# A change to a kernel

A Trainium2 kernel in raw Bass. Each change is traced through the code before it is run; then its result is given, and at the end why.

## The inputs

From the reference program:

~~~python
kernel_name = 'mk_gnn_resnorm_d2_gnn_r8_2656a6'
~~~

The reference program's inputs, by name, type and shape:

~~~text
x: float32 [12500, 32]
src: int32 [200000]
dst: int32 [200000]
edge_attr_3: float32 [200000, 3]
edge_weight: float32 [200000]
L1_gnn_w1: float32 [1, 64]
L1_gnn_b1: float32 [64]
L1_gnn_w2: float32 [64, 384]
L1_gnn_b2: float32 [384]
~~~

## The kernel

This version passes the check below. Parts that the changes do not touch are left out, as marked.

~~~python
import math
from contextlib import ExitStack
import concourse.bass as bass
from concourse import mybir
F32 = mybir.dt.float32
BF16 = mybir.dt.bfloat16
I32 = mybir.dt.int32
ALU = mybir.AluOpType
ACT = mybir.ActivationFunctionType
AX = mybir.AxisListType
P = 128
E = 200000
N = 12500
D = 32
MUL = 8
H = 64
RD = 6 * MUL * MUL
T = 16
COLS = 1568
BATCHES = COLS // T
PAIRS = BATCHES // 2
NPP = 98
SG = 4
GROUPS = T // SG
NC = 7
CHUNKS = NPP // NC
LAG = 3
BEFORE_ADDS = 4
SENTINEL = P * NPP
EPS = 1e-5
SPARE = P * NPP + 1
RC = NPP
LAST = P - 1
E_REST = E - LAST * COLS
N_REST = N - LAST * NPP
C_SS = 0.25
C_SV = 0.25
C_VS = math.sqrt(3.0) / (4.0 * math.sqrt(2.0))
# ... lines 39 to 41 left out
STEPS = {"layer0": 40, "chunks": 18, "layer1": 14}
class Steps:
    def __init__(self, eng, sem, base=0):
        self.eng, self.sem, self.base, self.n = eng, sem, base, 0
    def mark(self, ins):
        ins.then_inc(self.sem, 1)
        self.n += 1
    def settle(self):
        self.eng.wait_ge(self.sem, self.base + self.n)
def build_program(nc, x, src, dst, edge_attr, edge_weight, w1, b1, w2, b2, out):
    with ExitStack() as ctx:
        def sb(name, shape, dt=F32):
            return ctx.enter_context(nc.sbuf_tensor(name, shape, dt))
        def sem(name):
            return ctx.enter_context(nc.semaphore(name))
        def pair(name):
            return [sem(f"{name}_{k}") for k in range(2)]
        def dram(name, shape):
            return nc.dram_tensor(name, shape, F32, kind="Internal").ap()
# ... lines 61 to 72 left out
        unit = sb("unit", [P, COLS, 3])
        inv_len = sb("inv_len", [P, COLS])
        w_sb = sb("w_sb", [P, COLS])
        x_sb = sb("x_sb", [P, NPP, D])
        x1_sb = sb("x1_sb", [P, NPP, D])
        ident = sb("ident", [P, P])
        node_i = sb("node_i", [P, NPP], I32)
# ... lines 80 to 97 left out
        wc = sb("wc", [P, RD])
# ... lines 99 to 104 left out
        terms = [sb(f"terms{k}", [P, D, T + 1]) for k in range(2)]
        masks = [sb(f"masks{k}", [P, D, T + 1]) for k in range(2)]
        runs = [sb(f"runs{k}", [P, D, T + 1]) for k in range(2)]
        runs_t = [sb(f"runs_t{k}", [P, T, D]) for k in range(2)]
        frame = [sb(f"frame{k}", [P, T, 3, 3]) for k in range(2)]
        hot_p = [sb(f"hot_p{k}", [P, T, P], BF16) for k in range(2)]
        hot_j = [sb(f"hot_j{k}", [P, T, NPP], BF16) for k in range(2)]
        f_along = [sb(f"f_along{k}", [P, T, 2, MUL]) for k in range(2)]
        f_across = [sb(f"f_across{k}", [P, T, 2, 2, MUL]) for k in range(2)]
        hid = [sb(f"hid{k}", [P, T * P]) for k in range(2)]
        halves = [sb(f"halves{k}", [P, SG, D, MUL]) for k in range(2)]
        pos_c = [sb(f"pos_c{k}", [P, NC], I32) for k in range(2)]
        ngot = [sb(f"ngot{k}", [P, NC, D]) for k in range(2)]
        nout = [sb(f"nout{k}", [P, NC, D]) for k in range(2)]
# ... lines 119 to 143 left out
        prod = [sb(f"prod{k}", [P, SG, D, 2 * MUL]) for k in range(2)]
        sq = prod[0][:, :, :, :].rearrange("p a b c -> p (a b c)")
        part = sb("part", [P, 3, T, 3, MUL])
        back = sb("back", [P, 3, T, 3, MUL])
# ... lines 148 to 153 left out
        ps_r = ctx.enter_context(nc.psum_tensor("ps_r", [P, 2, 3, 512], F32))
        ps_m = ctx.enter_context(nc.psum_tensor("ps_m", [P, 2, 512], F32))
# ... lines 156 to 181 left out
        frame_stored = pair("frame_stored")
# ... lines 183 to 185 left out
        scanned = sem("scanned")
        runs_turned = sem("runs_turned")
        runs_stored = pair("runs_stored")
# ... lines 189 to 193 left out
        rotated_in = sem("rotated_in")
        turned_copied = sem("turned_copied")
        radial_ready = sem("radial_ready")
        multiplied = sem("multiplied")
        halves_ready = sem("halves_ready")
        summed = sem("summed")
        m0_copied = sem("m0_copied")
        masks2_ready = sem("masks2_ready")
        back_ready = sem("back_ready")
        rotated_out = sem("rotated_out")
        back_step = sem("back_step")
        carried = sem("carried")
        pos_ready = [sem(f"pos_ready{k}") for k in range(2)]
        tail_ready = [sem(f"tail_ready{k}") for k in range(2)]
# ... lines 208 to 236 left out
        def unsorted(eng):
            eng.wait_ge(flag_ready, 1)
            return eng.value_load(flag[0:1, 0:1], min_val=0, max_val=E) > 0
        def spread(ap, axis, n):
            a = ap.unsqueeze(axis)
            shape = list(a.shape)
            shape[axis] = n
            return a.to_broadcast(shape)
# ... lines 245 to 250 left out
        frame_rows = frame_d
        run_rows = [r.rearrange("(p t) f -> p (t f)", p=P) for r in (run1_d, run2_d)]
        x1_rows = x1_d.rearrange("(p j) f -> p (j f)", p=P)
        @block.sync
        def _(sp):
# ... lines 256 to 290 left out
            def layer0(i):
                for k in range(2):
                    b = 2 * i + k
                    sp.wait_ge(frame_ready, b + 1)
                    sp.dma_start(frame_rows[:, bass.ds(b * (T * 9), T * 9)],
                                 frame[k][:, :, :, :].rearrange("p t c a -> p (t c a)")
                                 ).then_inc(frame_stored[k], 16)
                    sp.wait_ge(runs_turned, b + 1)
                    sp.dma_start(run_rows[0][:, bass.ds(b * (T * D), T * D)],
                                 runs_t[k][:, :, :].rearrange("p t f -> p (t f)")
                                 ).then_inc(runs_stored[k], 16)
            with sp.Fori(0, PAIRS) as i:
                layer0(i)
            def nodes0(i):
                for k in range(2):
                    c = 2 * i + k
                    sp.wait_ge(nout_ready[0], c + 1)
                    sp.dma_start(x1_rows[:, bass.ds(c * (NC * D), NC * D)],
                                 nout[k][:, :, :].rearrange("p j f -> p (j f)")
                                 ).then_inc(nout_stored[0][k], 16)
            with sp.Fori(0, CHUNKS // 2) as i:
                nodes0(i)
            def layer1(i, first):
                for k in range(2):
                    b = 2 * i + k
                    if not first:
                        sp.wait_ge(radial_ready, GROUPS * (b - 1))
                        sp.wait_ge(back_ready, b - 1)
                    else:
                        sp.wait_ge(w_stored[0], 16 * 7)
                        sp.wait_ge(w_stored[1], 16 * 6)
                        sp.wait_ge(frame_stored[k], 16 * PAIRS)
                    sp.dma_start(hid[k][0:H, :],
                                 weight_t[bass.ds(b * T, T), :].rearrange("t p -> (t p)").partition_broadcast(H)
                                 ).then_inc(hid_loaded[k], 16)
                    sp.dma_start(frame[k][:, :, :, :].rearrange("p t c a -> p (t c a)"),
                                 frame_rows[:, bass.ds(b * (T * 9), T * 9)]).then_inc(frame_loaded[k], 16)
                    if not first:
                        store_runs2(b - 2, k)
            def store_runs2(b, k):
                sp.wait_ge(runs_turned, BATCHES + b + 1)
                sp.dma_start(run_rows[1][:, bass.ds(b * (T * D), T * D)],
                             runs_t[k][:, :, :].rearrange("p t f -> p (t f)")).then_inc(runs_stored[k], 16)
            layer1(0, True)
            with sp.Fori(1, PAIRS) as i:
                layer1(i, False)
            store_runs2(BATCHES - 2, 0)
            store_runs2(BATCHES - 1, 1)
            out_rows = out.rearrange("n f -> (n f)")[0:LAST * NPP * D].rearrange("(p j) -> p j", p=LAST)
            def nodes1(i):
                for k in range(2):
                    c = 2 * i + k
                    sp.wait_ge(nout_ready[1], c + 1)
                    for lo, hi in ((0, 112), (112, LAST)):
                        sp.dma_start(out_rows[lo:hi, bass.ds(c * (NC * D), NC * D)],
                                     nout[k][lo:hi, :, :].rearrange("p j f -> p (j f)")
                                     ).then_inc(nout_stored[1][k], 16)
# ... lines 348 to 355 left out
        def _(pool):
# ... lines 357 to 398 left out
            def runs_in_dram(layer):
                pool.wait_ge(runs_stored[0], 16 * PAIRS * (layer + 1))
                pool.wait_ge(runs_stored[1], 16 * PAIRS * (layer + 1))
            def nodes_in_dram():
                pool.wait_ge(nout_stored[0][0], 16 * (CHUNKS // 2))
                pool.wait_ge(nout_stored[0][1], 16 * (CHUNKS // 2))
            def nodes(i, layer, table, first):
                for k in range(2):
                    c = 2 * i + k
                    pool.wait_ge(pos_ready[layer], c + 1)
                    if not first:
                        pool.wait_ge(ngot_used[layer], c - 1)
                    pool.sem_inc(pool_go, 1)
                    for j in range(NC):
                        pool.indirect_dma_start(ngot[k][:, j, :], None, table,
                                                bass.IndirectOffsetOnAxis(ap=pos_c[k][:, j:j + 1], axis=0)
                                                ).then_inc(ngot_landed[layer][k], 16)
            runs_in_dram(0)
            nodes(0, 0, run1_d, True)
            with pool.Fori(1, CHUNKS // 2) as i:
                nodes(i, 0, run1_d, False)
            def add_axes(b, k):
                pool.wait_ge(back_ready, b + 1)
                pool.tensor_tensor(back[:, 0], back[:, 0], back[:, 1], ALU.add).then_inc(back_step, 1)
                if not isinstance(b, int) or b > 1:
                    pool.wait_ge(scanned, BATCHES + b - 1)
                pool.wait_ge(back_step, b + 1)
                pool.tensor_tensor(terms[k][:, MUL:D, 1:T + 1].rearrange("p (u i) t -> p t i u", i=3),
                                   back[:, 0], back[:, 2], ALU.add).then_inc(rotated_out, 1)
            def layer1(i, rounds):
                for k in range(2):
                    b = 2 * i + k
                    pool.wait_ge(idx_ready, BATCHES + b + 1)
                    if rounds > 0:
                        pool.wait_ge(rotated_in, b - 1)
                        pool.wait_ge(f0_copied, b - 1)
                    pool.sem_inc(pool_go, 1)
                    for t in range(T):
                        pool.indirect_dma_start(got[k][:, t, :], None, x1_d,
                                                bass.IndirectOffsetOnAxis(ap=idx[k][:, t:t + 1], axis=0)
                                                ).then_inc(got2_landed[k], 16)
                        if t == BEFORE_ADDS and 2 * rounds + k >= LAG:
                            add_axes(b - LAG, (k + LAG) % 2)
            nodes_in_dram()
            layer1(0, 0)
            layer1(1, 1)
            with pool.Fori(2, PAIRS) as i:
                layer1(i, 2)
            for b in range(BATCHES - LAG, BATCHES):
                add_axes(b, b % 2)
            runs_in_dram(1)
            nodes(0, 1, run2_d, True)
            with pool.Fori(1, CHUNKS // 2) as i:
                nodes(i, 1, run2_d, False)
        @block.scalar
        def _(act):
            for c in range((COLS + P - 1) // P):
                w = min(P, COLS - c * P)
                act.wait_ge(w_turned, c + 1)
                if c >= 2:
                    act.wait_ge(w_stored[c % 2], 16 * (c // 2))
                act.copy(wt_out[c % 2][0:w, :], ps_m[0:w, c % 2, 0:P]).then_inc(w_copied, 1)
            def spread_masks(b, k, done):
                act.copy(masks[k][:, :, 1:T + 1],
                         spread(same[:, bass.ds(b * T, T)], 1, D)).then_inc(done, 1)
            def turn_runs(k, done):
                act.copy(runs_t[k][:, :, :], runs[k][:, :, 1:T + 1].rearrange("p f t -> p t f")
                         ).then_inc(done, 1)
            def take_terms(i, k):
                act.wait_ge(got1_landed[k], 16 * T * (i + 1))
                act.copy(terms[k][:, :, 1:T + 1], got[k][:, :, :].rearrange("p t f -> p f t")
                         ).then_inc(terms1_ready, 1)
# ... lines 471 to 486 left out
            for k in range(2):
                act.wait_ge(scanned, k + 1)
                turn_runs(k, runs_turned)
            with act.Fori(1, PAIRS) as i:
                layer0(i)
            def nodes(layer):
                with act.Fori(0, CHUNKS // 2) as i:
                    for k in range(2):
                        c = 2 * i + k
                        act.wait_ge(var_ready[layer], c + 1)
                        act.activation(sdev[k][:, :], var[k][:, :], ACT.Sqrt).then_inc(sdev_ready[layer], 1)
            nodes(0)
            def scalars_and_masks(b, k):
                act.wait_ge(summed, GROUPS * (b + 1))
                if not isinstance(b, int) or b > 1:
                    act.wait_ge(scanned, BATCHES + b - 1)
                act.copy(terms[k][:, 0:MUL, 1:T + 1],
                         ps_m[:, k, :].rearrange("p (t o) -> p o t", o=D)[:, 0:MUL, :]).then_inc(m0_copied, 1)
                spread_masks(b, k, masks2_ready)
            def carry_and_turn(b, k, stores):
                act.wait_ge(scanned, BATCHES + b + 1)
                act.copy(terms[1 - k][:, :, 0:1], runs[k][:, :, T:T + 1]).then_inc(carried, 1)
                act.wait_ge(runs_stored[k], 16 * (PAIRS + stores))
                turn_runs(k, runs_turned)
            def layer1(i, first):
                for k in range(2):
                    b = 2 * i + k
                    act.wait_ge(hid_loaded[k], 16 * (i + 1))
                    act.activation(hid[k][0:H, :], hid[k][0:H, :], ACT.Relu, bias=b1_col[:, :],
                                   scale=w1_col[:, :]).then_inc(hid_ready, 1)
                    if not first:
                        carry_and_turn(b - 2, k, i - 1)
                    act.wait_ge(got2_landed[k], 16 * T * (i + 1))
                    if not first:
                        act.wait_ge(multiplied, GROUPS * (b - 1))
                    act.copy(f_along[k][:, :, 0, :], got[k][:, :, 0:MUL]).then_inc(f0_copied, 1)
                    act.copy(idx[k][:, :], src_all[:, bass.ds((b + 2) * T, T)]).then_inc(idx_ready, 1)
                    act.wait_ge(rotated_in, b + 1)
                    act.copy(f_across[k][:, :, 1, 0, :], f_across[k][:, :, 0, 1, :]).then_inc(turned_copied, 1)
                    act.activation(f_across[k][:, :, 1, 1, :], f_across[k][:, :, 0, 0, :], ACT.Copy,
                                   scale=-1.0).then_inc(turned_copied, 1)
                    if not (first and k == 0):
                        scalars_and_masks(b - 1, 1 - k)
            act.wait_ge(loaded_net, 64)
            layer1(0, True)
            with act.Fori(1, PAIRS) as i:
                layer1(i, False)
            carry_and_turn(BATCHES - 2, 0, PAIRS - 1)
            scalars_and_masks(BATCHES - 1, 1)
            carry_and_turn(BATCHES - 1, 1, PAIRS - 1)
            nodes(1)
        @block.tensor
        def _(pe):
            pe.wait_ge(worse_ready, 1)
            pe.matmul(ps_m[0:1, 0, 0:1], worse[:, :], ones[:, 0:1], start=True, stop=True).then_inc(worse_summed, 1)
            pe.wait_ge(loaded_w, 48)
            pe.wait_ge(consts_made, 5)
            with pe.If(unsorted(pe)):
                pe.wait_ge(u_hot, 1)
                pe.matmul(ps_r[:, 0, 0, 0:NPP], hot_p[1][:, 0, :], hot_p[1][:, 0, 0:NPP], start=True, stop=False,
                          skip_group_check=True).then_inc(u_hot_free, 1)
                with pe.Fori(0, BATCHES) as b:
                    pe.wait_ge(u_hot, b + 2)
                    for t in range(T):
                        mm = pe.matmul(ps_r[:, 0, 0, 0:NPP], hot_p[0][:, t, :], hot_j[0][:, t, :], start=False,
                                       stop=False, skip_group_check=True)
                    mm.then_inc(u_hot_free, 1)
                pe.matmul(ps_r[:, 0, 0, 0:NPP], hot_p[1][:, 0, :], hot_p[1][:, 0, 0:NPP], start=False, stop=True,
                          skip_group_check=True).then_inc(u_hot_free, 1)
                pe.wait_ge(u_local, 1)
                pe.matmul(ps_r[:, 1, 0, 0:1], before_p[:, :], tail[:, 0:1], start=True, stop=True).then_inc(u_base, 1)
# ... lines 558 to 583 left out
            pe.matmul(ps_r[:, 1, 0, 0:1], before_p[:, :], upto[:, NPP - 1:NPP], start=True, stop=True
                      ).then_inc(base_ready, 1)
            def nodes(i, layer, first):
                for k in range(2):
                    c = 2 * i + k
                    pe.wait_ge(pick_ready[layer], c + 1)
                    if not first:
                        pe.wait_ge(ngot_used[layer], c - 1)
                    for j in range(NC):
                        mm = pe.matmul(ps_m[:, k, j * D:(j + 1) * D], pick[k][:, j, :], tail[:, :],
                                       start=True, stop=True)
                    mm.then_inc(carry_ready[layer], 1)
            pe.wait_ge(tail_ready[0], 1)
            nodes(0, 0, True)
            with pe.Fori(1, CHUNKS // 2) as i:
                nodes(i, 0, False)
            def add_halves(b, k, g, free):
                pe.wait_ge(halves_ready, GROUPS * b + g + 1)
                if free is not None:
                    pe.wait_ge(free[0], free[1])
                    pe.wait_ge(free[2], free[3])
                for v in range(MUL):
                    mm = pe.matmul(ps_m[:, k, g * SG * D:(g + 1) * SG * D], ident[:, :],
                                   halves[g % 2][:, :, :, v].rearrange("p t o -> p (t o)"),
                                   start=(v == 0), stop=(v == MUL - 1))
                mm.then_inc(summed, 1)
            def layer1(i, first):
                for k in range(2):
                    b = 2 * i + k
                    pe.wait_ge(hid_ready, b + 1)
                    for g in range(GROUPS):
                        if not (first and k == 0 and g < 2):
                            pe.wait_ge(multiplied, GROUPS * b + g - 1)
                        for t in range(SG):
                            col = (g * SG + t) * P
                            h = hid[k][:, col:col + P]
                            pe.matmul(ps_r[:, g % 2, t // 2, 256 * (t % 2):256 * (t % 2) + 256], h,
                                      wc[:, 0:256], start=True, stop=True)
                            mm = pe.matmul(ps_r[:, g % 2, 2, 128 * t:128 * t + 128], h, wc[:, 256:384],
                                           start=True, stop=True)
                        mm.then_inc(radial_ready, 1)
                        if g >= 2:
                            add_halves(b, k, g - 2, (back_ready, b - 1, m0_copied, b - 1)
                                       if g == 2 and not first else None)
                        elif not (first and k == 0):
                            add_halves(b - 1, 1 - k, GROUPS - 2 + g, None)
            pe.wait_ge(wc_ready, 1)
            pe.wait_ge(ngot_used[0], CHUNKS)
            layer1(0, True)
            with pe.Fori(1, PAIRS) as i:
                layer1(i, False)
            add_halves(BATCHES - 1, 1, GROUPS - 2, None)
            add_halves(BATCHES - 1, 1, GROUPS - 1, None)
            pe.wait_ge(tail_ready[1], 1)
            nodes(0, 1, True)
            with pe.Fori(1, CHUNKS // 2) as i:
                nodes(i, 1, False)
        @block.vector
        def _(dve):
            s = Steps(dve, dve_step)
            def copy_idx(b, k, to=idx):
                dve.tensor_scalar(to[k][:, :], src_all[:, bass.ds(b * T, T)], 0.0, None, ALU.add).then_inc(idx_ready, 1)
            dve.memset(dst_i[96:P, E_REST:COLS], SENTINEL).then_inc(pads_set, 1)
            dve.memset(next_i[:, :], SENTINEL + 1).then_inc(pads_set, 1)
            dve.memset(src_all[96:P, E_REST:COLS], 0).then_inc(pads_set, 1)
            dve.memset(unit[96:P, E_REST:COLS, :], 1.0).then_inc(pads_set, 1)
            dve.memset(w_sb[96:P, E_REST:COLS], 0.0).then_inc(pads_set, 1)
            dve.memset(x_sb[96:P, N_REST:NPP, :], 0.0).then_inc(pads_set, 1)
            dve.memset(w2_sb[H:P, :], 0.0).then_inc(pads_set, 1)
            s.mark(dve.memset(ones[:, :], 1.0))
# ... lines 654 to 700 left out
                def count_batch(b):
                    dve.wait_ge(u_hot_free, b + 1)
                    make_hot(b, 0).then_inc(u_hot, 1)
# ... lines 704 to 855 left out
            def scan(b, k):
                s.mark(dve.tensor_copy(terms[k][:, :, 0:1], runs[1 - k][:, :, T:T + 1]))
                s.settle()
                scan_terms(k)
            def scan_terms(k):
                dve.tensor_tensor_scan(runs[k][:, :, :].rearrange("p f t -> p (f t)"),
                                       masks[k][:, :, :].rearrange("p f t -> p (f t)"),
                                       terms[k][:, :, :].rearrange("p f t -> p (f t)"),
                                       0.0, ALU.mult, ALU.add).then_inc(scanned, 1)
            def layer0(i, first):
                for k in range(2):
# ... lines 867 to 870 left out
                    if not first:
                        dve.wait_ge(frame_stored[k], 16 * i)
                    make_frame(b, k)
                    if not (first and k == 0):
                        dve.wait_ge(scanned, b)
                    dve.wait_ge(terms1_ready, b + 1)
                    dve.wait_ge(masks1_ready, b + 1)
                    if not first:
                        dve.wait_ge(runs_turned, b - 1)
                    scan(b, k)
                    if not first:
                        dve.wait_ge(got1_landed[k], 16 * T * (i + 1))
                        copy_idx(b + 2, k)
            def loop(body, count):
                s.base, s.n = s.base + s.n, 0
                body(0, True)
                start = s.base + s.n
                per = STEPS[body.__name__]
                with dve.Fori(1, count) as i:
                    s.base, s.n = start + (i - 1) * per, 0
                    body(i, False)
                    assert s.n == per, (body.__name__, s.n)
                s.base, s.n = start + (count - 1) * per, 0
            loop(layer0, PAIRS)
            dve.wait_ge(hot_counted, BATCHES)
            s.mark(dve.tensor_copy(deg[:, :], ps_r[:, 0, 0, 0:NPP]))
            s.settle()
# ... lines 898 to 924 left out
            def nodes(layer):
                weight = (inv_deg, has_edge)[layer]
                old = (x_sb, x1_sb)[layer]
                def copy_pos(c, k):
                    dve.tensor_scalar(pos_c[k][:, :], pos[:, bass.ds(c * NC, NC)], 0.0, None, ALU.add).then_inc(pos_ready[layer], 1)
                def chunks(i, first):
                    for k in range(2):
                        c = 2 * i + k
                        cut = bass.ds(c * NC, NC)
                        dve.tensor_tensor(pick[k][:, :, :], spread(first_node[:, :], 1, NC),
                                          spread(goes_on_j[:, cut], 2, P), ALU.is_equal
                                          ).then_inc(pick_ready[layer], 1)
                        dve.wait_ge(ngot_landed[layer][k], 16 * NC * (i + 1))
                        copy_pos(c + 2, k)
                        dve.wait_ge(carry_ready[layer], c + 1)
                        if not first:
                            dve.wait_ge(nout_stored[layer][k], (16, 32)[layer] * i)
                        o = nout[k][:, :, :]
                        dve.tensor_tensor(o, ngot[k][:, :, :],
                                          ps_m[:, k, 0:NC * D].rearrange("p (j f) -> p j f", f=D), ALU.add
                                          ).then_inc(ngot_used[layer], 1)
                        dve.wait_ge(ngot_used[layer], c + 1)
                        s.mark(dve.tensor_tensor(o, o, spread(weight[:, cut], 2, D), ALU.mult))
                        s.settle()
                        s.mark(dve.tensor_tensor(o, o, old[:, cut, :], ALU.add))
                        s.settle()
                        s.mark(dve.tensor_reduce(mean[:, :], o, AX.X, ALU.add))
                        s.settle()
                        s.mark(dve.tensor_scalar(mean[:, :], mean[:, :], -1.0 / D, None, ALU.mult))
                        s.settle()
                        s.mark(dve.tensor_tensor(o, o, spread(mean[:, :], 2, D), ALU.add))
                        s.settle()
                        s.mark(dve.tensor_tensor(nsq[:, :, :], o, o, ALU.mult))
                        s.settle()
                        s.mark(dve.tensor_reduce(var[k][:, :], nsq[:, :, :], AX.X, ALU.add))
                        s.settle()
                        dve.tensor_scalar(var[k][:, :], var[k][:, :], 1.0 / D, EPS, ALU.mult, ALU.add
                                          ).then_inc(var_ready[layer], 1)
                        dve.wait_ge(sdev_ready[layer], c + 1)
                        s.mark(dve.reciprocal(rstd[:, :], sdev[k][:, :]))
                        s.settle()
                        s.mark(dve.tensor_tensor(o, o, spread(rstd[:, :], 2, D), ALU.mult))
                        s.settle()
                        dve.tensor_scalar(x1_sb[:, cut, :], o, 0.0, None, ALU.add).then_inc(nout_ready[layer], 1)
                dve.wait_ge(scanned, BATCHES * (layer + 1))
                dve.tensor_copy(tail[:, :], runs[1][:, :, T]).then_inc(tail_ready[layer], 1)
                for k in range(2):
                    copy_pos(k, k)
                loop(chunks, CHUNKS // 2)
# ... lines 974 to 976 left out
            s.mark(dve.memset(terms[0][:, :, 0:1], 0.0))
            s.settle()
            def turn_back(b, k):
                dve.wait_ge(m0_copied, b + 1)
                dve.wait_ge(summed, GROUPS * (b + 1))
                if not isinstance(b, int) or b > 0:
                    dve.wait_ge(rotated_out, b)
                m = ps_m[:, k, :].rearrange("p (t o) -> p t o", o=D)
                for a in range(3):
                    ins = dve.tensor_tensor(back[:, a], spread(m[:, :, MUL * (a + 1):MUL * (a + 2)], 2, 3),
                                            spread(frame[k][:, :, :, a], 3, MUL), ALU.mult)
                    if a < 2:
                        s.mark(ins)
                ins.then_inc(back_ready, 1)
            def halve(b, g, first):
                q = g % 2
                dve.wait_ge(multiplied, GROUPS * b + g + 1)
                if not first:
                    dve.wait_ge(summed, GROUPS * b + g - 1)
                dve.tensor_tensor(halves[q][:, :, :, :], prod[q][:, :, :, 0:MUL], prod[q][:, :, :, MUL:2 * MUL],
                                  ALU.add).then_inc(halves_ready, 1)
            def scan2(b, k):
                dve.wait_ge(rotated_out, b + 1)
                dve.wait_ge(masks2_ready, b + 1)
                if not isinstance(b, int) or b > 0:
                    dve.wait_ge(carried, b)
                dve.wait_ge(runs_turned, BATCHES + b - 1)
                scan_terms(k)
            def layer1(i, first):
                for k in range(2):
                    b = 2 * i + k
                    dve.wait_ge(got2_landed[k], 16 * T * (i + 1))
                    dve.wait_ge(frame_loaded[k], 16 * (i + 1))
                    f1 = got[k][:, :, MUL:D].rearrange("p t (v c) -> p t v c", c=3)
                    for c in range(3):
                        s.mark(dve.tensor_tensor(part[:, c], spread(f1[:, :, :, c], 2, 3),
                                                 spread(frame[k][:, :, c, :], 3, MUL), ALU.mult))
                    if not (first and k == 0):
                        halve(b - 1, GROUPS - 1, False)
                    s.settle()
                    s.mark(dve.tensor_tensor(part[:, 0], part[:, 0], part[:, 1], ALU.add))
                    s.settle()
                    s.mark(dve.tensor_tensor(f_along[k][:, :, 1, :], part[:, 0, :, 0, :], part[:, 2, :, 0, :], ALU.add))
                    dve.tensor_tensor(f_across[k][:, :, 0, :, :], part[:, 0, :, 1:3, :], part[:, 2, :, 1:3, :],
                                      ALU.add).then_inc(rotated_in, 1)
                    dve.wait_ge(f0_copied, b + 1)
                    dve.wait_ge(rotated_in, b + 1)
                    for g in range(GROUPS):
                        cut = slice(SG * g, SG * (g + 1))
                        q = g % 2
                        dve.wait_ge(radial_ready, GROUPS * b + g + 1)
                        if not (first and k == 0 and g < 2):
                            dve.wait_ge(halves_ready, GROUPS * b + g - 1)
                        dve.tensor_tensor(prod[q][:, :, 0:2 * MUL, :],
                                          ps_r[:, q, 0:2, :].rearrange("p n (t u v) -> p (n t) u v", t=2, u=2 * MUL),
                                          spread(f_along[k][:, cut, :, :].rearrange("p t a v -> p t (a v)"), 2, 2 * MUL),
                                          ALU.mult)
                        if g > 0:
                            halve(b, g - 1, first and k == 0 and g < 3)
                        else:
                            dve.wait_ge(turned_copied, 2 * (b + 1))
                        dve.tensor_tensor(prod[q][:, :, 2 * MUL:4 * MUL, :].rearrange("p t (c u) v -> p t c u v", c=2),
                                          spread(ps_r[:, q, 2, :].rearrange("p (t u v) -> p t u v", t=SG, u=MUL), 2, 2),
                                          spread(f_across[k][:, cut, :, :, :].rearrange("p t c a v -> p t c (a v)"),
                                                 3, MUL), ALU.mult).then_inc(multiplied, 1)
                        if g == 1 and not (first and k == 0):
                            turn_back(b - 1, 1 - k)
                        if g == 2 and not (first and k == 0):
                            scan2(b - 1, 1 - k)
            loop(layer1, PAIRS)
            halve(BATCHES - 1, GROUPS - 1, False)
            turn_back(BATCHES - 1, 1)
            scan2(BATCHES - 1, 1)
            nodes(1)
_INS = ['x', 'src', 'dst', 'edge_attr_3', 'edge_weight', 'L1_gnn_w1', 'L1_gnn_b1', 'L1_gnn_w2', 'L1_gnn_b2']
def kernel(**inputs):
    import numpy as _np
    import concourse.bacc as _bacc
    from concourse import mybir as _mybir
    from concourse.bass_utils import run_bass_kernel_spmd as _run
    nc = _bacc.Bacc("TRN2", target_bir_lowering=False, num_devices=1)
    arrays, args = {}, []
    for name in _INS:
        a = _np.ascontiguousarray(inputs[name])
        arrays[f"in_{name}_dram"] = a
        args.append(nc.dram_tensor(f"in_{name}_dram", a.shape, _mybir.dt.from_np(a.dtype), kind="ExternalInput").ap())
    args.append(nc.dram_tensor("out_0_dram", (N, D), _mybir.dt.float32, kind="ExternalOutput").ap())
    build_program(nc, *args)
    r = _run(nc, [arrays], core_ids=[0])
    return r.results[0]["out_0_dram"]
~~~

## The check

Each version is built for the chip and then run in the instruction-level simulator with its race detector on. The run must end, and the outputs must be finite and agree with the reference within bounds. A version can fail by a data race, a semaphore race, a deadlock, NaN or inf, wrong values, a read of memory that it has not written, or a refusal by the build. The simulator fills memory that was never written with NaN and refuses most reads of bytes that still belong to an earlier tile.

## Change 1, to the kernel above

~~~diff
--- before.py
+++ after.py
@@ -24,8 +24,6 @@
 GROUPS = T // SG
 NC = 7
 CHUNKS = NPP // NC
-LAG = 3
-BEFORE_ADDS = 4
 SENTINEL = P * NPP
 EPS = 1e-5
 SPARE = P * NPP + 1
@@ -73,7 +71,8 @@
         unit = sb("unit", [P, COLS, 3])
         inv_len = sb("inv_len", [P, COLS])
         w_sb = sb("w_sb", [P, COLS])
-        x_sb = sb("x_sb", [P, NPP, D])
+        x_room = sb("x_room", [P, T * D * MUL])
+        x_sb = x_room[:, 0:NPP * D].rearrange("p (j f) -> p j f", f=D)
         x1_sb = sb("x1_sb", [P, NPP, D])
         ident = sb("ident", [P, P])
         node_i = sb("node_i", [P, NPP], I32)
@@ -107,12 +106,14 @@
         runs = [sb(f"runs{k}", [P, D, T + 1]) for k in range(2)]
         runs_t = [sb(f"runs_t{k}", [P, T, D]) for k in range(2)]
         frame = [sb(f"frame{k}", [P, T, 3, 3]) for k in range(2)]
+        frame_b = [sb(f"frame_b{k}", [P, T, 3, 3]) for k in range(2)]
         hot_p = [sb(f"hot_p{k}", [P, T, P], BF16) for k in range(2)]
         hot_j = [sb(f"hot_j{k}", [P, T, NPP], BF16) for k in range(2)]
         f_along = [sb(f"f_along{k}", [P, T, 2, MUL]) for k in range(2)]
         f_across = [sb(f"f_across{k}", [P, T, 2, 2, MUL]) for k in range(2)]
         hid = [sb(f"hid{k}", [P, T * P]) for k in range(2)]
-        halves = [sb(f"halves{k}", [P, SG, D, MUL]) for k in range(2)]
+        halves = [room.rearrange("p (t o v) -> p t o v", o=D, v=MUL) for room in
+                  (unit[:, :, :].rearrange("p t c -> p (t c)")[:, 0:T * D * MUL], x_room[:, :])]
         pos_c = [sb(f"pos_c{k}", [P, NC], I32) for k in range(2)]
         ngot = [sb(f"ngot{k}", [P, NC, D]) for k in range(2)]
         nout = [sb(f"nout{k}", [P, NC, D]) for k in range(2)]
@@ -201,7 +202,8 @@
         masks2_ready = sem("masks2_ready")
         back_ready = sem("back_ready")
         rotated_out = sem("rotated_out")
-        back_step = sem("back_step")
+        axes_summed = sem("axes_summed")
+        frame_b_loaded = pair("frame_b_loaded")
         carried = sem("carried")
         pos_ready = [sem(f"pos_ready{k}") for k in range(2)]
         tail_ready = [sem(f"tail_ready{k}") for k in range(2)]
@@ -310,32 +312,42 @@
                                  ).then_inc(nout_stored[0][k], 16)
             with sp.Fori(0, CHUNKS // 2) as i:
                 nodes0(i)
-            def layer1(i, first):
+            def back_frame(b, k):
+                if not isinstance(b, int) or b > 1:
+                    sp.wait_ge(back_ready, b - 1)
+                sp.dma_start(frame_b[k][:, :, :, :].rearrange("p t c a -> p (t c a)"),
+                             frame_rows[:, bass.ds(b * (T * 9), T * 9)]).then_inc(frame_b_loaded[k], 16)
+            def store_runs2(b, k):
+                sp.wait_ge(runs_turned, BATCHES + b + 1)
+                sp.dma_start(run_rows[1][:, bass.ds(b * (T * D), T * D)],
+                             runs_t[k][:, :, :].rearrange("p t f -> p (t f)")).then_inc(runs_stored[k], 16)
+            def layer1(i):
                 for k in range(2):
                     b = 2 * i + k
-                    if not first:
+                    if not isinstance(b, int) or b > 1:
                         sp.wait_ge(radial_ready, GROUPS * (b - 1))
-                        sp.wait_ge(back_ready, b - 1)
+                        sp.wait_ge(rotated_in, b - 1)
                     else:
                         sp.wait_ge(w_stored[0], 16 * 7)
                         sp.wait_ge(w_stored[1], 16 * 6)
-                        sp.wait_ge(frame_stored[k], 16 * PAIRS)
+                        sp.wait_ge(frame_stored[0], 16 * PAIRS)
+                        sp.wait_ge(frame_stored[1], 16 * PAIRS)
                     sp.dma_start(hid[k][0:H, :],
                                  weight_t[bass.ds(b * T, T), :].rearrange("t p -> (t p)").partition_broadcast(H)
                                  ).then_inc(hid_loaded[k], 16)
                     sp.dma_start(frame[k][:, :, :, :].rearrange("p t c a -> p (t c a)"),
                                  frame_rows[:, bass.ds(b * (T * 9), T * 9)]).then_inc(frame_loaded[k], 16)
-                    if not first:
-                        store_runs2(b - 2, k)
-            def store_runs2(b, k):
-                sp.wait_ge(runs_turned, BATCHES + b + 1)
-                sp.dma_start(run_rows[1][:, bass.ds(b * (T * D), T * D)],
-                             runs_t[k][:, :, :].rearrange("p t f -> p (t f)")).then_inc(runs_stored[k], 16)
-            layer1(0, True)
-            with sp.Fori(1, PAIRS) as i:
-                layer1(i, False)
-            store_runs2(BATCHES - 2, 0)
-            store_runs2(BATCHES - 1, 1)
+                    if not isinstance(b, int) or b > 0:
+                        back_frame(b - 1, 1 - k)
+                    if not isinstance(b, int) or b > 2:
+                        store_runs2(b - 3, 1 - k)
+            layer1(0)
+            layer1(1)
+            with sp.Fori(2, PAIRS) as i:
+                layer1(i)
+            back_frame(BATCHES - 1, 1)
+            for b in range(BATCHES - 3, BATCHES):
+                store_runs2(b, b % 2)
             out_rows = out.rearrange("n f -> (n f)")[0:LAST * NPP * D].rearrange("(p j) -> p j", p=LAST)
             def nodes1(i):
                 for k in range(2):
@@ -417,14 +429,6 @@
             nodes(0, 0, run1_d, True)
             with pool.Fori(1, CHUNKS // 2) as i:
                 nodes(i, 0, run1_d, False)
-            def add_axes(b, k):
-                pool.wait_ge(back_ready, b + 1)
-                pool.tensor_tensor(back[:, 0], back[:, 0], back[:, 1], ALU.add).then_inc(back_step, 1)
-                if not isinstance(b, int) or b > 1:
-                    pool.wait_ge(scanned, BATCHES + b - 1)
-                pool.wait_ge(back_step, b + 1)
-                pool.tensor_tensor(terms[k][:, MUL:D, 1:T + 1].rearrange("p (u i) t -> p t i u", i=3),
-                                   back[:, 0], back[:, 2], ALU.add).then_inc(rotated_out, 1)
             def layer1(i, rounds):
                 for k in range(2):
                     b = 2 * i + k
@@ -437,15 +441,10 @@
                         pool.indirect_dma_start(got[k][:, t, :], None, x1_d,
                                                 bass.IndirectOffsetOnAxis(ap=idx[k][:, t:t + 1], axis=0)
                                                 ).then_inc(got2_landed[k], 16)
-                        if t == BEFORE_ADDS and 2 * rounds + k >= LAG:
-                            add_axes(b - LAG, (k + LAG) % 2)
             nodes_in_dram()
             layer1(0, 0)
-            layer1(1, 1)
-            with pool.Fori(2, PAIRS) as i:
-                layer1(i, 2)
-            for b in range(BATCHES - LAG, BATCHES):
-                add_axes(b, b % 2)
+            with pool.Fori(1, PAIRS) as i:
+                layer1(i, 1)
             runs_in_dram(1)
             nodes(0, 1, run2_d, True)
             with pool.Fori(1, CHUNKS // 2) as i:
@@ -497,27 +496,35 @@
                         act.activation(sdev[k][:, :], var[k][:, :], ACT.Sqrt).then_inc(sdev_ready[layer], 1)
             nodes(0)
             def scalars_and_masks(b, k):
-                act.wait_ge(summed, GROUPS * (b + 1))
+                act.wait_ge(summed, b + 1)
                 if not isinstance(b, int) or b > 1:
                     act.wait_ge(scanned, BATCHES + b - 1)
                 act.copy(terms[k][:, 0:MUL, 1:T + 1],
-                         ps_m[:, k, :].rearrange("p (t o) -> p o t", o=D)[:, 0:MUL, :]).then_inc(m0_copied, 1)
+                         ps_m[:, 0, :].rearrange("p (t o) -> p o t", o=D)[:, 0:MUL, :]).then_inc(m0_copied, 1)
                 spread_masks(b, k, masks2_ready)
-            def carry_and_turn(b, k, stores):
+            def vectors(b, k):
+                act.wait_ge(axes_summed, b + 1)
+                act.copy(terms[k][:, MUL:D, 1:T + 1].rearrange("p (u i) t -> p t i u", i=3),
+                         ps_m[:, 1, 0:T * 3 * MUL].rearrange("p (t i u) -> p t i u", i=3, u=MUL)
+                         ).then_inc(rotated_out, 1)
+            def carry_and_turn(b, k):
                 act.wait_ge(scanned, BATCHES + b + 1)
                 act.copy(terms[1 - k][:, :, 0:1], runs[k][:, :, T:T + 1]).then_inc(carried, 1)
-                act.wait_ge(runs_stored[k], 16 * (PAIRS + stores))
+                if not isinstance(b, int) or b > 1:
+                    act.wait_ge(runs_stored[k], 8 * (2 * PAIRS + b - k))
+                else:
+                    act.wait_ge(runs_stored[k], 16 * PAIRS)
                 turn_runs(k, runs_turned)
-            def layer1(i, first):
+            def layer1(i):
                 for k in range(2):
                     b = 2 * i + k
                     act.wait_ge(hid_loaded[k], 16 * (i + 1))
                     act.activation(hid[k][0:H, :], hid[k][0:H, :], ACT.Relu, bias=b1_col[:, :],
                                    scale=w1_col[:, :]).then_inc(hid_ready, 1)
-                    if not first:
-                        carry_and_turn(b - 2, k, i - 1)
+                    if not isinstance(b, int) or b > 1:
+                        scalars_and_masks(b - 2, k)
                     act.wait_ge(got2_landed[k], 16 * T * (i + 1))
-                    if not first:
+                    if not isinstance(b, int) or b > 1:
                         act.wait_ge(multiplied, GROUPS * (b - 1))
                     act.copy(f_along[k][:, :, 0, :], got[k][:, :, 0:MUL]).then_inc(f0_copied, 1)
                     act.copy(idx[k][:, :], src_all[:, bass.ds((b + 2) * T, T)]).then_inc(idx_ready, 1)
@@ -525,15 +532,18 @@
                     act.copy(f_across[k][:, :, 1, 0, :], f_across[k][:, :, 0, 1, :]).then_inc(turned_copied, 1)
                     act.activation(f_across[k][:, :, 1, 1, :], f_across[k][:, :, 0, 0, :], ACT.Copy,
                                    scale=-1.0).then_inc(turned_copied, 1)
-                    if not (first and k == 0):
-                        scalars_and_masks(b - 1, 1 - k)
+                    if not isinstance(b, int) or b > 1:
+                        vectors(b - 2, k)
+                        carry_and_turn(b - 2, k)
             act.wait_ge(loaded_net, 64)
-            layer1(0, True)
-            with act.Fori(1, PAIRS) as i:
-                layer1(i, False)
-            carry_and_turn(BATCHES - 2, 0, PAIRS - 1)
-            scalars_and_masks(BATCHES - 1, 1)
-            carry_and_turn(BATCHES - 1, 1, PAIRS - 1)
+            layer1(0)
+            layer1(1)
+            with act.Fori(2, PAIRS) as i:
+                layer1(i)
+            for b in (BATCHES - 2, BATCHES - 1):
+                scalars_and_masks(b, b % 2)
+                vectors(b, b % 2)
+                carry_and_turn(b, b % 2)
             nodes(1)
         @block.tensor
         def _(pe):
@@ -597,43 +607,61 @@
             nodes(0, 0, True)
             with pe.Fori(1, CHUNKS // 2) as i:
                 nodes(i, 0, False)
-            def add_halves(b, k, g, free):
-                pe.wait_ge(halves_ready, GROUPS * b + g + 1)
-                if free is not None:
-                    pe.wait_ge(free[0], free[1])
-                    pe.wait_ge(free[2], free[3])
-                for v in range(MUL):
-                    mm = pe.matmul(ps_m[:, k, g * SG * D:(g + 1) * SG * D], ident[:, :],
-                                   halves[g % 2][:, :, :, v].rearrange("p t o -> p (t o)"),
+            def add_halves(b, k, vs):
+                if vs[0] == 0:
+                    pe.wait_ge(halves_ready, GROUPS * (b + 1))
+                    if not isinstance(b, int) or b > 0:
+                        pe.wait_ge(back_ready, b)
+                        pe.wait_ge(m0_copied, b)
+                for v in vs:
+                    mm = pe.matmul(ps_m[:, 0, :], ident[:, :], halves[k][:, :, :, v],
                                    start=(v == 0), stop=(v == MUL - 1))
-                mm.then_inc(summed, 1)
-            def layer1(i, first):
+                if vs[-1] == MUL - 1:
+                    mm.then_inc(summed, 1)
+            def add_axes(b):
+                pe.wait_ge(back_ready, b + 1)
+                if not isinstance(b, int) or b > 0:
+                    pe.wait_ge(rotated_out, b)
+                for a in range(3):
+                    mm = pe.matmul(ps_m[:, 1, 0:T * 3 * MUL], ident[:, :],
+                                   back[:, a].rearrange("p t i u -> p (t i u)"), start=(a == 0), stop=(a == 2))
+                mm.then_inc(axes_summed, 1)
+            def radial(b, k, g):
+                if not isinstance(b, int) or b > 0 or g > 1:
+                    pe.wait_ge(multiplied, GROUPS * b + g - 1)
+                for t in range(SG):
+                    col = (g * SG + t) * P
+                    h = hid[k][:, col:col + P]
+                    pe.matmul(ps_r[:, g % 2, t // 2, 256 * (t % 2):256 * (t % 2) + 256], h,
+                              wc[:, 0:256], start=True, stop=True)
+                    mm = pe.matmul(ps_r[:, g % 2, 2, 128 * t:128 * t + 128], h, wc[:, 256:384],
+                                   start=True, stop=True)
+                mm.then_inc(radial_ready, 1)
+            def layer1(i):
                 for k in range(2):
                     b = 2 * i + k
                     pe.wait_ge(hid_ready, b + 1)
-                    for g in range(GROUPS):
-                        if not (first and k == 0 and g < 2):
-                            pe.wait_ge(multiplied, GROUPS * b + g - 1)
-                        for t in range(SG):
-                            col = (g * SG + t) * P
-                            h = hid[k][:, col:col + P]
-                            pe.matmul(ps_r[:, g % 2, t // 2, 256 * (t % 2):256 * (t % 2) + 256], h,
-                                      wc[:, 0:256], start=True, stop=True)
-                            mm = pe.matmul(ps_r[:, g % 2, 2, 128 * t:128 * t + 128], h, wc[:, 256:384],
-                                           start=True, stop=True)
-                        mm.then_inc(radial_ready, 1)
-                        if g >= 2:
-                            add_halves(b, k, g - 2, (back_ready, b - 1, m0_copied, b - 1)
-                                       if g == 2 and not first else None)
-                        elif not (first and k == 0):
-                            add_halves(b - 1, 1 - k, GROUPS - 2 + g, None)
+                    radial(b, k, 0)
+                    radial(b, k, 1)
+                    if not isinstance(b, int) or b > 1:
+                        add_axes(b - 2)
+                    if not isinstance(b, int) or b > 0:
+                        add_halves(b - 1, 1 - k, (0, 1, 2))
+                    radial(b, k, 2)
+                    if not isinstance(b, int) or b > 0:
+                        add_halves(b - 1, 1 - k, (3, 4, 5))
+                    radial(b, k, 3)
+                    if not isinstance(b, int) or b > 0:
+                        add_halves(b - 1, 1 - k, (6, 7))
             pe.wait_ge(wc_ready, 1)
             pe.wait_ge(ngot_used[0], CHUNKS)
-            layer1(0, True)
-            with pe.Fori(1, PAIRS) as i:
-                layer1(i, False)
-            add_halves(BATCHES - 1, 1, GROUPS - 2, None)
-            add_halves(BATCHES - 1, 1, GROUPS - 1, None)
+            layer1(0)
+            layer1(1)
+            with pe.Fori(2, PAIRS) as i:
+                layer1(i)
+            add_axes(BATCHES - 2)
+            add_halves(BATCHES - 1, 1, tuple(range(MUL)))
+            add_axes(BATCHES - 1)
             pe.wait_ge(tail_ready[1], 1)
             nodes(0, 1, True)
             with pe.Fori(1, CHUNKS // 2) as i:
@@ -881,16 +909,17 @@
                     if not first:
                         dve.wait_ge(got1_landed[k], 16 * T * (i + 1))
                         copy_idx(b + 2, k)
-            def loop(body, count):
+            def loop(body, count, peeled=1):
                 s.base, s.n = s.base + s.n, 0
-                body(0, True)
+                for i in range(peeled):
+                    body(i, i == 0)
                 start = s.base + s.n
                 per = STEPS[body.__name__]
-                with dve.Fori(1, count) as i:
-                    s.base, s.n = start + (i - 1) * per, 0
+                with dve.Fori(peeled, count) as i:
+                    s.base, s.n = start + (i - peeled) * per, 0
                     body(i, False)
                     assert s.n == per, (body.__name__, s.n)
-                s.base, s.n = start + (count - 1) * per, 0
+                s.base, s.n = start + (count - peeled) * per, 0
             loop(layer0, PAIRS)
             dve.wait_ge(hot_counted, BATCHES)
             s.mark(dve.tensor_copy(deg[:, :], ps_r[:, 0, 0, 0:NPP]))
@@ -977,24 +1006,28 @@
             s.mark(dve.memset(terms[0][:, :, 0:1], 0.0))
             s.settle()
             def turn_back(b, k):
+                dve.wait_ge(summed, b + 1)
                 dve.wait_ge(m0_copied, b + 1)
-                dve.wait_ge(summed, GROUPS * (b + 1))
+                if isinstance(b, int):
+                    dve.wait_ge(frame_b_loaded[k], 16 * (b // 2 + 1))
+                else:
+                    dve.wait_ge(frame_b_loaded[k], 8 * (b - k + 2))
                 if not isinstance(b, int) or b > 0:
-                    dve.wait_ge(rotated_out, b)
-                m = ps_m[:, k, :].rearrange("p (t o) -> p t o", o=D)
+                    dve.wait_ge(axes_summed, b)
+                m = ps_m[:, 0, :].rearrange("p (t o) -> p t o", o=D)
                 for a in range(3):
                     ins = dve.tensor_tensor(back[:, a], spread(m[:, :, MUL * (a + 1):MUL * (a + 2)], 2, 3),
-                                            spread(frame[k][:, :, :, a], 3, MUL), ALU.mult)
+                                            spread(frame_b[k][:, :, :, a], 3, MUL), ALU.mult)
                     if a < 2:
                         s.mark(ins)
                 ins.then_inc(back_ready, 1)
-            def halve(b, g, first):
+            def halve(b, k, g):
                 q = g % 2
                 dve.wait_ge(multiplied, GROUPS * b + g + 1)
-                if not first:
-                    dve.wait_ge(summed, GROUPS * b + g - 1)
-                dve.tensor_tensor(halves[q][:, :, :, :], prod[q][:, :, :, 0:MUL], prod[q][:, :, :, MUL:2 * MUL],
-                                  ALU.add).then_inc(halves_ready, 1)
+                if g == 0 and (not isinstance(b, int) or b > 1):
+                    dve.wait_ge(summed, b - 1)
+                dve.tensor_tensor(halves[k][:, SG * g:SG * (g + 1)], prod[q][:, :, :, 0:MUL],
+                                  prod[q][:, :, :, MUL:2 * MUL], ALU.add).then_inc(halves_ready, 1)
             def scan2(b, k):
                 dve.wait_ge(rotated_out, b + 1)
                 dve.wait_ge(masks2_ready, b + 1)
@@ -1012,7 +1045,9 @@
                         s.mark(dve.tensor_tensor(part[:, c], spread(f1[:, :, :, c], 2, 3),
                                                  spread(frame[k][:, :, c, :], 3, MUL), ALU.mult))
                     if not (first and k == 0):
-                        halve(b - 1, GROUPS - 1, False)
+                        halve(b - 1, 1 - k, GROUPS - 1)
+                    if not first:
+                        turn_back(b - 2, k)
                     s.settle()
                     s.mark(dve.tensor_tensor(part[:, 0], part[:, 0], part[:, 1], ALU.add))
                     s.settle()
@@ -1032,21 +1067,21 @@
                                           spread(f_along[k][:, cut, :, :].rearrange("p t a v -> p t (a v)"), 2, 2 * MUL),
                                           ALU.mult)
                         if g > 0:
-                            halve(b, g - 1, first and k == 0 and g < 3)
+                            halve(b, k, g - 1)
                         else:
                             dve.wait_ge(turned_copied, 2 * (b + 1))
                         dve.tensor_tensor(prod[q][:, :, 2 * MUL:4 * MUL, :].rearrange("p t (c u) v -> p t c u v", c=2),
                                           spread(ps_r[:, q, 2, :].rearrange("p (t u v) -> p t u v", t=SG, u=MUL), 2, 2),
                                           spread(f_across[k][:, cut, :, :, :].rearrange("p t c a v -> p t c (a v)"),
                                                  3, MUL), ALU.mult).then_inc(multiplied, 1)
-                        if g == 1 and not (first and k == 0):
-                            turn_back(b - 1, 1 - k)
-                        if g == 2 and not (first and k == 0):
-                            scan2(b - 1, 1 - k)
-            loop(layer1, PAIRS)
-            halve(BATCHES - 1, GROUPS - 1, False)
-            turn_back(BATCHES - 1, 1)
-            scan2(BATCHES - 1, 1)
+                        if g == 2 and not first:
+                            scan2(b - 2, k)
+            loop(layer1, PAIRS, 2)
+            halve(BATCHES - 1, 1, GROUPS - 1)
+            for b in (BATCHES - 2, BATCHES - 1):
+                turn_back(b, b % 2)
+                scan2(b, b % 2)
+            nodes(1)
             nodes(1)
 _INS = ['x', 'src', 'dst', 'edge_attr_3', 'edge_weight', 'L1_gnn_w1', 'L1_gnn_b1', 'L1_gnn_w2', 'L1_gnn_b2']
 def kernel(**inputs):
~~~

### Trace

1. The diff, hunk by hunk.
- `LAG` and `BEFORE_ADDS` removed.
- `x_room` [P, 4096] holds `x_sb` as a view of its first 3136 columns.
- `frame_b[2]` is added. `halves[2]` become views of `unit` and `x_room`, each covering all 16 edges.
- `back_step` gives way to `axes_summed` and `frame_b_loaded`.
- Sync: `back_frame`, `store_runs2` at b-3, two peeled pairs.
- Pool: `add_axes` removed.
- Scalar: scalars, vectors, carry at b-2; m0 read from `ps_m` bank 0, vectors from bank 1.
- Tensor: `add_halves` over the whole batch into bank 0; `add_axes` into bank 1; `radial` factored out.
- Vector: `loop(..., peeled)`, `turn_back` and `scan2` at b-2, `halve` by batch parity. The tail ends with an added `nodes(1)` above the context line `nodes(1)`.

2. Space per partition: the old `halves` took 2*4096 = 8192 B. New bytes are (4096-3136)*4 = 3840 and `frame_b` 2*576 = 1152. The total shrinks by 3200 B. `unit` has 4704 floats, above 4096, so its view fits.

3. Are aliased bytes still needed? `x_sb` as `old` is read only by Vector's `nodes(0)`, which precedes layer 1 on Vector with settled steps. `unit` is filled before layer 1; its reader `make_frame` is partly left out, but its call sits in Vector's layer 0, and `frame_stored` completes from its output. Tensor reads `halves[k]` only after `halves_ready >= 4(b+1)`, so all four quarters are written first.

4. Reuse of `halves[k]`: at g = 0 and b > 1, `dve.wait_ge(summed, b - 1)` says batch b-2 is fully summed. For b = 2 it waits 1, which is batch 0. This closes.

5. PSUM bank 0: could Tensor overwrite it under a reader? `add_halves(b)` waits `back_ready, b` and `m0_copied, b`, covering Vector's and Scalar's reads of batch b-1. Those readers are themselves ordered by `dve.wait_ge(m0_copied, b + 1)`. The split matmuls (0..2, 3..5, 6..7) have other groups between them only in `ps_r`, so the page on PSUM's rule that a first matmul clears its whole bank does no harm here. Width is 16*32 = 512 fp32, one bank.

6. PSUM bank 1: `add_axes(b)` waits `rotated_out, b`, so Scalar has read batch b-1; 384 columns fit. `back` is rewritten only after `axes_summed, b`. The summation now runs on Tensor from SBUF `back`, with `ident` stationary, both fp32; Scalar may read PSUM and write SBUF.

7. Frames: `frame[k]` reload for b waits `rotated_in, b - 1`, covering batch b-2. `frame_b[k]` for b waits `back_ready, b - 1`, also batch b-2. Load counts: b = 2, k = 0 gives 8*4 = 32, the second load; b = 97, k = 1 gives 16*49. Both right.

8. Does the deeper pipeline cycle? Take b = 2. Sync iteration 1 issued `back_frame(0)`. Tensor iteration 1 gave `summed` 1; Scalar copies m0 of batch 0 at the start of its b = 2, before waiting on `rotated_in` 3. Vector then runs `turn_back(0)`, whose `back_ready` 1 feeds `add_axes(0)`; `vectors(0)` gives `rotated_out` 1, and `scan2(0)` runs at g = 2. Tensor's radial groups 0 and 1 precede that wait and need `multiplied` 7 and 8; Vector reaches 8 at g = 3 of batch 1. No cycle appears.

9. A middle trip, b = 50: `carry_and_turn(48)` needs 8*(98+48) = 16*73 on `runs_stored[0]`, i.e. 24 layer-1 stores, batches 0 to 46. Sync issues 46 in its iteration 49, whose waits are older. The tail: `turn_back(96)` needs `summed` 97, from Tensor's iteration 97; `add_axes(96)`, `add_halves(97)`, `add_axes(97)` follow Vector's order. Closed.

10. Step count: per k there are 3 parts, 2 marks in `turn_back`, one add and one f_along: 7, so 14 per pair, equal to `STEPS`. With peeled = 2 the base is start + (i-2)*14, and trips i = 2..48 follow correctly.

11. `terms[k]`: scalars wait `scanned, BATCHES + b - 1`, i.e. batch b-2's scan; `vectors` follow on Scalar; `scan2` waits `rotated_out`, `masks2_ready` and `carried`. `runs[k]` reuse waits `runs_turned`. Pool's removed adds leave only gathers, still gated by `rotated_in` and `f0_copied`.

12. Now the tail: is `nodes(1)` run twice? The diff has `+            nodes(1)` followed by an unchanged `nodes(1)`, and the hunk's 21 new lines include both. Vector therefore runs the layer-1 node pass again; Sync, Pool, Scalar and Tensor run it once.

13. Does the second pass block? It waits `scanned >= 196`, `ngot_landed` at most 16*7*7 = 784, `carry_ready` at most 14, `sdev_ready` at most 14, `nout_stored` at most 32*6 = 192. The first pass reached or will reach each; no hang. Its extra increments only raise counts beyond Sync's and Pool's last waits of 14.

14. What orders its writes? Second-pass `chunks(0, True)` skips `nout_stored` and writes `o = nout[0]` after waits already met. Sync's stores of chunk 12 read `nout[0]` after `nout_ready[1] >= 13`. The first pass's last wait on `nout_stored[1][0]` was 32*6 = 192 at c = 12, covering chunks 0 to 10 only. Chunk 12 would bring it to 224, which no Vector line awaits.

15. Does another wait order it indirectly? At c = 13, `nout_stored[1][1] >= 192` covers chunk 11. Scalar, Tensor and Pool wait on nothing from these final stores. The same holds for chunk 13 and `nout[1]` at second-pass c = 1. The Trainium skill's DMA page says completion is known only from the full semaphore increment, so elapsed time orders nothing.

16. `pos_c`, `pick`, `tail` and `var` rewrites in the second pass are behind first-pass waits on their readers. Lines after `nodes1` in Sync are left out, so any final store from `x1_sb` there is not judged.

17. Forecast: the deeper pipeline holds. The duplicated `nodes(1)` overwrites `nout` while final output stores may read it, with no ordering on any schedule. A data race is expected first; changed output bytes would be only its consequence.

Verdict before the run: it fails with a data race (chance of passing: 6 in 100).

### Result

The version failed with a data race.

~~~text
RaceCondition: Single-core race (core 0)
WRITE(pos_c0) without proper synchronization with prior op WRITE(pos_c0) which is DVE instruction #4978, but this WRITE is only synchronized with DVE instructions through #4975.
Prior Instruction I-3359 : DVE TensorScalarPtr out=[dt.int32@pos_c0_set:[[7, 128], [1, 7]]] in=[dt.int32@pos_set:[[112, 128], [1, 7]], 0] op0=AluOpType.add reverse0=False op1=AluOpType.bypass reverse1=False apply_transpose=False is_tensor_scalar_addr=False is_scalar_tensor_tensor=False is_tensor_tensor_scan=False negate_second_output=False  update:S[pos_ready1]++1
Current Instruction I-3363 : DVE TensorScalarPtr wait:S[ngot_landed1_0]>=112 out=[dt.int32@pos_c0_set:[[7, 128], [1, 7]]] in=[dt.int32@pos_set+14:[[112, 128], [1, 7]], 0] op0=AluOpType.add reverse0=False op1=AluOpType.bypass reverse1=False apply_transpose=False is_tensor_scalar_addr=False is_scalar_tensor_tensor=False is_tensor_tensor_scan=False negate_second_output=False  update:S[pos_ready1]++1
~~~

## Trying a fix

Step 12 found it: Vector calls `nodes(1)` twice. The second pass's `copy_pos` writes `pos_c0` in I-3359; I-3363 rewrites it at offset 14, but `ngot_landed1_0` >= 112 was met in the first pass, so nothing orders the two writes. One call must go.

~~~diff
--- before.py
+++ after.py
@@ -1083,5 +1083,4 @@
                 scan2(b, b % 2)
             nodes(1)
-            nodes(1)
 _INS = ['x', 'src', 'dst', 'edge_attr_3', 'edge_weight', 'L1_gnn_w1', 'L1_gnn_b1', 'L1_gnn_w2', 'L1_gnn_b2']
 def kernel(**inputs):
~~~

With one call, `ngot_landed` reaches 112 only after Pool's gathers, which follow `pos_ready`, so the wait again orders the rewrite of `pos_c0`. Vector's 14 chunks match the other engines' counts. The message arose in the second pass, after the deeper layer 1 had run on Vector without a report. What remains is the value comparison: a wrong sum or frame there could have been hidden, though steps 5 to 10 find the counts and slices consistent. Chance of passing: 94 in 100.

The patched version passed the check.

The pass confirms that, with one call, the simulator finds no race and values within bounds; the patched version was not run on a chip. The patch cures the fault and gives up nothing: the deeper pipeline stays. The value doubt in the forecast did not come true. One correction: "rewrites it at offset 14" is false, since `pos_set+14` is the input, and both writes start at the beginning of `pos_c0`.

## Why change 1 failed

The message's rule is that a write must be synchronized with an earlier write of the same bytes, even when both are Vector's. Before the change, `pos_ready` released Pool's gathers through `pos_c[0]`, so their landing proved the earlier write complete.

On a chip the named pair looks harmless: Pool's printed code gathers no more from `pos_c0`. The extra pass also rewrites `nout` with later stores unawaited; not run, so harm is unclear.

The trace in hindsight. The forecast was right, but by another pair: step 14 named `nout[0]` against the store of chunk 12, while the message names two Vector writes of `pos_c0`. Step 12 decided it by finding the doubled `nodes(1)`. Step 16 passed near the pair: it weighed `pos_c` only against "their readers", and the conflict was with an earlier write, behind a wait already met. The `nout` race of step 14 rests on printed lines (192 awaited, 224 needed), was not reached by the failing run, and is absent from the patched version. The patched version's pass settles, for the check only, the pipeline doubts of steps 3 to 11. Steps 3 and 16 noted left-out lines without resting the verdict on them.

To carry over. When a block of code is run a second time on one engine, check each wait against the value its semaphore already holds, and then each rewrite against earlier writes as well as readers: a wait that the first pass already met proves nothing about work issued in the second.
